# A change to a kernel

A Trainium2 kernel in raw Bass. Each change is traced through the code before it is run; then its result is given, and at the end why.

## The inputs

The reference program's inputs, by name, type and shape:

~~~text
x: float32 [32, 128, 2048]
cond_128: float32 [32, 128]
fside_S_0: float32 [128]
L0_cond_weight: float32 [128, 32, 9]
L0_cond_c_weight: float32 [128, 128]
L1_cond_W0: float32 [128, 128]
L1_cond_b0: float32 [128]
L1_cond_W1: float32 [128, 128]
L1_cond_b1: float32 [128]
L1_cond_W2: float32 [128, 8]
L1_cond_b2: float32 [8]
L1_cond_weight: float32 [8, 128, 128, 1]
L1_cond_bias_k: float32 [8, 128]
L2_cond_W0: float32 [128, 128]
L2_cond_b0: float32 [128]
L2_cond_W1: float32 [128, 128]
L2_cond_b1: float32 [128]
L2_cond_W2: float32 [128, 8]
L2_cond_b2: float32 [8]
L2_cond_weight: float32 [8, 128, 128, 1]
L2_cond_bias_k: float32 [8, 128]
L3_cond_weight: float32 [128, 32, 9]
L3_cond_c_weight: float32 [128, 128]
~~~

## The kernel

This version passes the check below. Parts that the changes do not touch are left out, as marked.

~~~python
from contextlib import ExitStack
import concourse.bass as bass
from concourse import mybir
F32 = mybir.dt.float32
F32R = mybir.dt.float32r
ALU = mybir.AluOpType
ACT = mybir.ActivationFunctionType
AX = mybir.AxisListType
N, C, L = 32, 128, 2048
G = 4
GC = C // G
TAPS, PAD = 9, 4
PH = C // GC
S = L // PH
SHIFTS = TAPS + PH - 1
TURNS = 3 * SHIFTS
K = 8
D = 128
DMA = 16
# ... lines 20 to 25 stand in the diff
        def sb(name, shape, dt=F32):
            return ctx.enter_context(nc.sbuf_tensor(name, shape, dt))
# ... lines 28 to 33 stand in the diff
        y_lo = sb("y_lo", [C, G, S], F32R)
        z_hi = sb("z_hi", [C, PH, S + 2], F32R)
        z_lo = sb("z_lo", [C, PH, S + 2], F32R)
        out_taps = sb("out_taps", [C, G, S])
        out_planes = sb("out_planes", [C, PH, S])
# ... lines 39 to 42 left out
        mix2_wT = sb("mix2_wT", [C, K, C])
# ... lines 44 to 50 left out
        att_tab = sb("att_tab", [C, N, ATT])
        agg = sb("agg", [C, 2, N])
        bias_tab = sb("bias_tab", [C, N, BIAS])
        ident = sb("ident", [C, C])
# ... lines 55 to 72 stand in the diff
        bias_k = [o1[0:K, 1576 + 128 * l:1704 + 128 * l] for l in range(2)]
        hid = [[o1[:, 1832 + 32 * (2 * l + m):1864 + 32 * (2 * l + m)] for m in range(2)] for l in range(2)]
        op = out_planes[:, :, :].rearrange("c p s -> c (p s)")
        ctx_in = [op[:, 288 + 128 * l:416 + 128 * l] for l in range(2)]
        cond_in = op[0:N, 0:128]
        mix2_in = out_taps[:, 0:G // 2, :].rearrange("o g (k i) -> o (g k) i", i=C)
        soft = sb("soft", [N, 64])
# ... lines 80 to 83 left out
        att_inv = [soft[:, 36 + l:37 + l] for l in range(2)]
        attT_sb = sb("attT_sb", [K, 2, N])
        spread = sb("spread", [N, N, 2 * K])
        ps = ctx.enter_context(nc.psum_tensor("ps", [C, 8, 512], F32))
# ... lines 88 to 97 stand in the diff
        bias_k_in = sem("bias_k_in")
        mix1_arrived = sem("mix1_arrived")
        mix2_arrived = sem("mix2_arrived")
# ... lines 101 to 106 stand in the diff
        taps_lo_done = [sem(f"taps_lo_done{l}") for l in range(2)]
        mlp_rows_in = sem("mlp_rows_in")
# ... lines 109 to 115 stand in the diff
        bias_tab_done = sem("bias_tab_done")
        hidden_psum = sem("hidden_psum")
        hidden_done = sem("hidden_done")
# ... lines 119 to 126 left out
        att_tab_done = sem("att_tab_done")
        agg_psum = sem("agg_psum")
        agg_done = sem("agg_done")
        mixed_psum = sem("mixed_psum")
        mixed_step = sem("mixed_step")
        mix2T_psum = sem("mix2T_psum")
        mix2T_done = sem("mix2T_done")
        halo_done = sem("halo_done")
# ... lines 135 to 140 stand in the diff
        y_hi_done = sem("y_hi_done")
        y_lo_done = sem("y_lo_done")
        mats_step = sem("mats_step")
        prod_done = sem("prod_done")
        prod_summed = sem("prod_summed")
# ... lines 146 to 150 left out
        z_lo_done = sem("z_lo_done")
# ... lines 152 to 160 left out
        def wait(eng, s, value):
            if not isinstance(value, int) or value > 0:
                eng.wait_ge(s, value)
        class Step:
            def __init__(self, half, parity):
                self.half, self.parity, self.i = half, parity, 2 * half + parity
            def has(self, d):
                return not isinstance(self.half, int) or 0 <= self.i + d < N
            def at(self, i):
                return isinstance(self.half, int) and self.i == i
            def par(self, d):
# ... lines 172 to 178 stand in the diff
        def prod_at(t, d):
            if t.at(-d):
                return ps[:, 6:7, 384:512]
            return ps[:, bank(t, d - 1):bank(t, d - 1) + G, 0:C]
        def planes(buf, s):
            return buf[:, PH * s.start:PH * s.stop].rearrange("c (s p) -> c p s", p=PH)
        def half(h):
            return slice(h * S // 2, (h + 1) * S // 2)
# ... lines 187 to 189 left out
        def rows(r):
            return slice(GC * r, GC * r + GC)
        @block.sync
# ... lines 193 to 199 stand in the diff
                sp.wait_ge(out_act, 2 * (b + 1))
                sp.wait_ge(out_dve, 2 * (b + 1))
                wait(sp, out_woven, b)
                for g in range(G):
                    sp.dma_start(out_planes[rows(g), :, :], out_taps[:, g, :])\
                      .then_inc(out_relaid, DMA)
            def store(t, d):
                b = t.i + d
                sp.wait_ge(out_woven, b + 1)
                sp.dma_start(out[b], out_sb[t.par(d)][:, :]).then_inc(out_stored[t.par(d)], DMA)
            def spread_mix_w(t, d):
                b = t.i + d
                sp.wait_ge(prod_hi_done, b + 1)
                sp.wait_ge(prod_lo_done, b + 1)
                wait(sp, mix_done, PH * (b - 1))
                for p in range(PH):
                    sp.dma_start(mix_w[t.par(d)][rows(p), :, :, :].rearrange("o g h z -> o g (h z)").bitcast(F32),
# ... lines 217 to 245 stand in the diff
                if g < 2:
                    sp.wait_ge(out_act, 2 * b + g + 1)
                else:
                    sp.wait_ge(out_dve, 2 * b + g - 1)
                if g == 0:
                    sp.wait_ge(out_woven, b)
                sp.dma_start(out_planes[rows(g), :, :], out_taps[:, g, :])\
                  .then_inc(last_relaid[g], DMA)
            for h in range(2):
                sp.wait_ge(last_woven[h], 1)
                sp.dma_start(out[b, :, h * L // 2:(h + 1) * L // 2], out_sb[b % 2][:, h * L // 2:(h + 1) * L // 2])\
                  .then_inc(out_stored[b % 2], DMA)
            sp.wait_ge(out_stored[0], DMA * (N // 2))
# ... lines 259 to 264 stand in the diff
                wait(pool, out_stored[t.par(d)], DMA * t.pair(d))
# ... lines 266 to 283 stand in the diff
                    pool.memset(w[:, TAPS:SHIFTS, :].bitcast(F32), 0.0).then_inc(taps_zeroed, 1)
# ... lines 285 to 309 stand in the diff
                    act.wait_ge(conv0_done, G * b + g + 1)
                    act.activation(y_hi[:, g, :], ps[:, bank(t, 0) + g, :], ACT.Identity,
                                   bias=bias_tab[:, b, g:g + 1]).then_inc(y_hi_done, 1)
            def high_z(t):
                b = t.i
                if t.at(0):
                    act.wait_ge(bias_tab_done, 3)
                for h in range(2):
                    act.wait_ge(mix_done, PH * b + 2 * h + 2)
                    k = bank(t, 0) + 2 * h
                    act.activation(z_hi[:, 2 * h:2 * h + 2, 1:S + 1], ps[:, k:k + 2, :], ACT.Identity,
                                   bias=bias_tab[:, b, 2 * G:BIAS]).then_inc(z_hi_done, 1)
            def evac_out(t, d):
                b = t.i + d
                wait(act, out_relaid, RELAY * b)
                for g in range(2):
                    act.wait_ge(conv3_done, G * b + g + 1)
                    act.activation(out_taps[:, g, :], ps[:, bank(t, d) + g, :], ACT.Identity,
                                   bias=bias_tab[:, b, G + g:G + g + 1]).then_inc(out_act, 1)
            def weave_last(h):
                s = slice(0, S // 2)
                act.activation(out_sb[1][:, 0:L // 2].rearrange("c (s p) -> c p s", p=PH), out_planes[:, :, s],
                               ACT.Copy).then_inc(last_woven[h], 1)
            def taps_high(l, p):
                act.wait_ge(taps_zeroed, 4 * (l + 1))
# ... lines 335 to 337 left out
            def gelus(m):
                act.wait_ge(hidden_psum, m + 1)
                for l in range(2):
                    act.activation(hid[l][m], ps[:, 6, 64 + 32 * (2 * m + l):96 + 32 * (2 * m + l)], ACT.Gelu,
# ... lines 342 to 411 stand in the diff
            act.wait_ge(out_stored[1], DMA * (N // 2 - 1))
            weave_last(0)
        @block.vector
        def _(dve):
# ... lines 416 to 422 stand in the diff
                for g in range(G):
                    dve.wait_ge(y_hi_done, G * b + g + 1)
                    dve.scalar_tensor_tensor(out=y_lo[:, g, :], in0=ps[:, bank(t, 0) + g, :],
                                             scalar=bias_tab[:, b, g:g + 1],
                                             in1=y_hi[:, g, :].bitcast(F32), op0=ALU.add, op1=ALU.subtract)\
                       .then_inc(y_lo_done, 1)
            def low_z(t):
                b = t.i
                for h in range(2):
                    dve.wait_ge(z_hi_done, 2 * b + h + 1)
                    k = bank(t, 0) + 2 * h
                    dve.scalar_tensor_tensor(out=z_lo[:, 2 * h:2 * h + 2, 1:S + 1], in0=ps[:, k:k + 2, :],
                                             scalar=bias_tab[:, b, 2 * G:BIAS],
                                             in1=z_hi[:, 2 * h:2 * h + 2, 1:S + 1].bitcast(F32),
                                             op0=ALU.add, op1=ALU.subtract).then_inc(z_lo_done, 1)
            def evac_out(t, d):
                b = t.i + d
                wait(dve, out_relaid, RELAY * b)
                for g in range(2, G):
                    dve.wait_ge(conv3_done, G * b + g + 1)
                    dve.tensor_scalar(out_taps[:, g, :], ps[:, bank(t, d) + g, :],
                                      bias_tab[:, b, G + g:G + g + 1], None, ALU.add).then_inc(out_dve, 1)
            def mix_matrices(t, d):
# ... lines 446 to 452 stand in the diff
                        if k:
                            dve.wait_ge(mats_step, 2 * K * b + 2 * (k - 1) + l + 1)
                        inputs = [w[:, k, :], (src if k else ident)[:, :]]
# ... lines 456 to 459 left out
                        dve.scalar_tensor_tensor(out=o, in0=inputs[0], scalar=att_tab[:, b, K * l + k:K * l + k + 1],
                                                 in1=inputs[1], op0=ALU.mult, op1=ALU.add).then_inc(mats_step, 1)
            def split_product(t, d):
                b = t.i + d
                dve.wait_ge(prod_done, G * (b + 1))
                wait(dve, mix_w_spread[t.par(d - 1)], RELAY * (t.pair(d - 1) + 1) if not (t.at(-d)) else 0)
                at = prod_at(t, d)
                dve.tensor_reduce(out=prod_sum[:, :], in_=at.rearrange("m r z -> m z r"), axis=AX.X, op=ALU.add)\
                   .then_inc(prod_summed, 1)
                dve.wait_ge(prod_summed, b + 1)
# ... lines 470 to 472 left out
                                  op=ALU.subtract)\
                   .then_inc(prod_lo_done, 1)
# ... lines 475 to 481 stand in the diff
            def taps_low(l, p):
                dve.wait_ge(taps_hi_done[l], p + 1)
                dve.tensor_tensor(out=phase_columns(taps_lo, l, p), in0=taps_raw[l][:, :, :],
                                  in1=phase_columns(taps_hi, l, p).bitcast(F32), op=ALU.subtract)\
# ... lines 486 to 540 stand in the diff
                dve.wait_ge(att_step, 2 * l + 1)
                dve.tensor_scalar(att[l], att_exp[l], att_inv[l], None, ALU.mult).then_inc(att_step, 1)
            dve.wait_ge(att_step, 4)
            dve.tensor_tensor(out=spread[:, :, :],
# ... lines 545 to 582 stand in the diff
            dve.wait_ge(out_stored[1], DMA * (N // 2 - 1))
            dve.tensor_copy(out_sb[1][:, L // 2:L].rearrange("c (s p) -> c p s", p=PH), out_planes[:, :, S // 2:S])\
               .then_inc(last_woven[1], 1)
        @block.tensor
        def _(pe):
            def conv_turns(first_bank, l, hi, lo, done, turns):
                for n in turns:
                    k, d = n // SHIFTS, n % SHIFTS
                    w, a = ((taps_hi[l], hi), (taps_lo[l], hi), (taps_hi[l], lo))[k]
                    for g in range(G):
                        tile = pe.matmul(ps[:, first_bank + g, :], w[rows(g), d, :],
                                         a[rows(g), d % PH, d // PH:d // PH + S], start=(n == 0), stop=(n == TURNS - 1))
                        if n == TURNS - 1:
                            tile.then_inc(done, 1)
            def conv0(t, turns=range(TURNS)):
# ... lines 598 to 603 stand in the diff
                    part = [n for n in turns if (n >= 2 * SHIFTS) == low]
                    if low and part and part[0] == 2 * SHIFTS:
                        pe.wait_ge(x_lo_done, b + 1)
                    conv_turns(bank(t, 0), 0, x_hi[t.par(0)], x_lo[t.par(0)], conv0_done, part)
            def conv3(t, d, turns=range(TURNS)):
# ... lines 609 to 614 stand in the diff
                pe.wait_ge(mats_step, 2 * K * (b + 1))
                at = prod_at(t, d)
                if t.at(-d):
# ... lines 618 to 623 stand in the diff
            def mix(t):
# ... lines 625 to 631 stand in the diff
                    for h, a in ((0, y_hi), (0, y_lo), (1, y_hi)):
                        for p in range(PH):
                            tile = pe.matmul(ps[:, bank(t, 0) + p, :], w[rows(p), g, h, :], a[rows(p), g, :],
# ... lines 635 to 639 left out
            def one(t):
# ... lines 641 to 647 left out
                if t.has(-1):
                    conv3(t, -1, range(mid, TURNS))
                if t.has(0):
# ... lines 651 to 677 stand in the diff
                if m == 0:
                    pe.wait_ge(condT_done, 1)
                else:
                    pe.wait_ge(hidden_done, 2)
                for l in range(2):
                    at = 64 + 32 * (2 * m + l)
                    last = pe.matmul(ps[:, 6, at:at + 32], mlp_w[l][m], condT if m == 0 else hid[l][0],
                                     start=True, stop=True)
                last.then_inc(hidden_psum, 1)
            def logits():
                pe.wait_ge(hidden_done, 4)
                pe.wait_ge(key_w_in, 2 * DMA)
                pe.wait_ge(key_b_in, 2 * DMA)
                for l in range(2):
                    o = ps[0:N, 6, 192 + K * l:192 + K * l + K]
                    pe.matmul(o, hid[l][1], key_w[l], start=True, stop=False)
                    last = pe.matmul(o, ones[0:1, 0:N], key_b[l], start=False, stop=True)
                last.then_inc(logits_psum, 1)
            zero, first = Step(0, 0), Step(0, 1)
# ... lines 697 to 751 stand in the diff
            for t in ALL[2 * LOOP[1]:]:
                one(t)
# ... lines 754 to 776 left out
~~~

## The check

Each version is built for the chip and then run in the instruction-level simulator with its race detector on. The run must end, and the outputs must be finite and agree with the reference within bounds. A version can fail by a data race, a semaphore race, a deadlock, NaN or inf, wrong values, a read of memory that it has not written, or a refusal by the build. The simulator fills memory that was never written with NaN and refuses most reads of bytes that still belong to an earlier tile.

## Change 1, to the kernel above

~~~diff
--- before.py
+++ after.py
@@ -20,6 +20,7 @@
 RELAY = G * DMA
 ATT = 2 * K
 BIAS = 2 * G + 1
+PLANED = 4
 def conditioned_residual_kernel(nc, x, cond, side, conv0_w, ctx0_w, mix1, mix2, conv3_w, ctx3_w, out):
     ctx = ExitStack()
     with ctx:
@@ -28,6 +29,7 @@
         def sem(name):
             return ctx.enter_context(nc.semaphore(name))
         x_in = [sb(f"x_in{i}", [C, L]) for i in range(2)]
+        x_planes = sb("x_planes", [C, PH, S])
         x_hi = [sb(f"x_hi{i}", [C, PH, S + 2], F32R) for i in range(2)]
         x_lo = [sb(f"x_lo{i}", [C, PH, S + 2], F32R) for i in range(2)]
         y_hi = sb("y_hi", [C, G, S], F32R)
@@ -55,18 +57,19 @@
         fold = sb("fold", [C, GC])
         ones = sb("ones", [GC, C])
         o0, o1 = out_sb[0], out_sb[1]
-        mlp_col = sb("mlp_col", [C, N + 4])
+        mlp_col = sb("mlp_col", [C, N + 5])
+        side_col = mlp_col[:, N + 4:N + 5]
         condT = mlp_col[:, 0:N]
         taps_raw = [sb(f"taps_raw{l}", [C, TAPS, GC]) for l in range(2)]
         conv_in = [o0[:, 288 * l:288 * l + GC * TAPS].rearrange("o (c k) -> o c k", k=TAPS) for l in range(2)]
-        side_groups = o0[0:G, 576:576 + GC]
-        side_steps = o0[0:GC, 608:608 + G * N].rearrange("o (g n) -> o g n", g=G)
-        repeat = [o0[0:GC, 736 + C * l:736 + C * l + C] for l in range(2)]
-        mixed_terms = o0[:, 1024:1024 + N * K].rearrange("c (n k) -> c n k", k=K)
+        columns = [o0[:, 576 + C * l:704 + C * l] for l in range(2)]
+        of_group = sb("of_group", [C, G])
+        ctxT = [o1[:, 512 * l:512 * l + C] for l in range(2)]
+        ctx_cols = [o1[:, 512 * l + C:512 * l + 2 * C].rearrange("c (g n) -> c g n", g=G) for l in range(2)]
+        mixed_terms = o0[:, 1024:1024 + N * K].rearrange("c (k n) -> c k n", k=K)
         mixed_sum = o0[:, 1280:1280 + N]
-        ctx_rep = [o1[:, 512 * l:512 * l + 512] for l in range(2)]
         mlp_w = [[o1[:, 1024 + 256 * l + 128 * m:1152 + 256 * l + 128 * m] for m in range(2)] for l in range(2)]
-        mlp_rows = out_planes[0:4, 0, 160:288]
+        mlp_rows = out_planes[0:5, 0, 160:288]
         mlp_b = [[mlp_col[:, N + 2 * l + m:N + 2 * l + m + 1] for m in range(2)] for l in range(2)]
         key_w = [o1[:, 1544 + K * l:1544 + K * l + K] for l in range(2)]
         key_b = [o1[0:1, 1560 + K * l:1560 + K * l + K] for l in range(2)]
@@ -88,10 +91,7 @@
         conv_w_in = [sem(f"conv_w_in{l}") for l in range(2)]
         ctx_w_in = [sem(f"ctx_w_in{l}") for l in range(2)]
         cond_arrived = sem("cond_arrived")
-        side_in = sem("side_in")
-        repeat_done = sem("repeat_done")
-        sideT_psum = sem("sideT_psum")
-        side_steps_done = sem("side_steps_done")
+        columns_done = sem("columns_done")
         hidden_w_in = [sem(f"hidden_w_in{m}") for m in range(2)]
         key_w_in = sem("key_w_in")
         key_b_in = sem("key_b_in")
@@ -101,6 +101,7 @@
         ident_step = sem("ident_step")
         bias_tab_zeroed = sem("bias_tab_zeroed")
         fold_done = sem("fold_done")
+        of_group_done = sem("of_group_done")
         taps_zeroed = sem("taps_zeroed")
         taps_raw_step = [sem(f"taps_raw_step{l}") for l in range(2)]
         taps_hi_done = [sem(f"taps_hi_done{l}") for l in range(2)]
@@ -109,7 +110,9 @@
         condT_psum = sem("condT_psum")
         condT_done = sem("condT_done")
         ctxT_psum = sem("ctxT_psum")
-        ctx_rep_done = sem("ctx_rep_done")
+        ctxT_done = sem("ctxT_done")
+        ctx_psum = sem("ctx_psum")
+        ctx_cols_done = sem("ctx_cols_done")
         gelu_tables = sem("gelu_tables")
         exp_tables = sem("exp_tables")
         bias_psum = sem("bias_psum")
@@ -135,6 +138,7 @@
         x0_halves = [sem(f"x0_half{h}") for h in range(2)]
         x0_high = sem("x0_high")
         x_loaded = [sem(f"x_loaded{i}") for i in range(2)]
+        x_planed = sem("x_planed")
         x_hi_done = sem("x_hi_done")
         x_lo_done = sem("x_lo_done")
         conv0_done = sem("conv0_done")
@@ -172,7 +176,7 @@
                 return (self.parity + d) % 2
             def pair(self, d):
                 return self.half + (self.parity + d) // 2
-        LOOP = (1, (N - 4) // 2)
+        LOOP = (2, (N - 4) // 2)
         ALL = [Step(i // 2, i % 2) for i in range(N + 1)]
         def bank(t, d):
             return G * t.par(d)
@@ -193,7 +197,10 @@
         def _(sp):
             def load_x(t, d):
                 b = t.i + d
-                wait(sp, x_lo_done, b - 1)
+                if isinstance(b, int) and b - 2 < PLANED:
+                    wait(sp, x_lo_done, b - 1)
+                else:
+                    sp.wait_ge(x_planed, b - 1 - PLANED)
                 sp.dma_start(x_in[t.par(d)][:, :], x[b]).then_inc(x_loaded[t.par(d)], DMA)
             def relay_out(t, d):
                 b = t.i + d
@@ -217,29 +224,43 @@
                                  prod[:, :, :].rearrange("m h z -> m (h z)").bitcast(F32))\
                       .then_inc(mix_w_spread[t.par(d)], DMA)
             def one(t):
-                if t.has(-2) and not t.at(N + 1):
+                if t.has(-2):
                     relay_out(t, -2)
-                if t.has(-2) and not t.at(N + 1):
+                if t.has(4):
+                    load_x(t, 4)
+                if t.has(-2):
                     store(t, -2)
                 if t.has(1):
                     spread_mix_w(t, 1)
-                if t.has(4):
-                    load_x(t, 4)
-            sp.dma_start(conv_in[0], conv0_w).then_inc(conv_w_in[0], DMA)
+            def early(t):
+                if t.has(-2):
+                    relay_out(t, -2)
+                    store(t, -2)
+                spread_mix_w(t, 1)
+                load_x(t, 3)
             for h in range(2):
                 sp.dma_start(x_in[0][:, h * L // 2:(h + 1) * L // 2], x[0, :, h * L // 2:(h + 1) * L // 2])\
                   .then_inc(x0_halves[h], DMA)
+            for l, m in enumerate((mix1, mix2)):
+                sp.dma_start(mlp_w[l][0], m[0]).then_inc(hidden_w_in[0], DMA)
+            sp.dma_start(mlp_rows[4:5, :], side.rearrange("(a c) -> a c", a=1)).then_inc(mlp_rows_in, DMA)
+            for l, m in enumerate((mix1, mix2)):
+                sp.dma_start(mlp_w[l][1], m[2]).then_inc(hidden_w_in[1], DMA)
+            for l, w in enumerate((ctx0_w, ctx3_w)):
+                sp.dma_start(ctx_in[l], w).then_inc(ctx_w_in[l], DMA)
             sp.dma_start(conv_in[1], conv3_w).then_inc(conv_w_in[1], DMA)
-            sp.dma_start(x_in[1][:, :], x[1]).then_inc(x_loaded[1], DMA)
             sp.dma_start(mix2_in, mix2[6].rearrange("k o i -> o k i")).then_inc(mix2_arrived, DMA)
             sp.dma_start(mix1_w[:, :, :], mix1[6].rearrange("k o i -> o k i")).then_inc(mix1_arrived, DMA)
+            sp.dma_start(x_in[1][:, :], x[1]).then_inc(x_loaded[1], DMA)
             zero = Step(0, 0)
             load_x(zero, 2)
             spread_mix_w(zero, 0)
+            load_x(zero, 3)
             spread_mix_w(zero, 1)
-            load_x(zero, 3)
-            load_x(zero, 4)
-            for t in ALL[1:]:
+            for t in ALL[1:PLANED]:
+                early(t)
+            load_x(ALL[PLANED - 1], 4)
+            for t in ALL[PLANED:]:
                 one(t)
             b = N - 1
             for g in range(G):
@@ -259,6 +280,12 @@
             sp.wait_ge(out_stored[1], DMA * (N // 2 + 1))
         @block.gpsimd
         def _(pool):
+            def plane_x(t, d):
+                b = t.i + d
+                pool.wait_ge(x_loaded[t.par(d)], DMA * (t.pair(d) + t.par(d)))
+                pool.wait_ge(x_lo_done, b)
+                pool.wait_ge(x_hi_done, b)
+                pool.tensor_copy(x_planes[:, :, :], planes(x_in[t.par(d)], slice(0, S))).then_inc(x_planed, 1)
             def weave_out(t, d):
                 b = t.i + d
                 pool.wait_ge(out_relaid, RELAY * (b + 1))
@@ -266,18 +293,20 @@
                 pool.tensor_copy(out_sb[t.par(d)][:, :].rearrange("c (s p) -> c p s", p=PH), out_planes[:, :, :])\
                     .then_inc(out_woven, 1)
             def one(t):
-                if t.has(-2) and not t.at(N + 1):
+                if t.has(2):
+                    plane_x(t, 2)
+                if t.has(-2):
                     weave_out(t, -2)
+            def early(t):
+                if t.has(-2):
+                    weave_out(t, -2)
+                if t.i + 2 >= PLANED:
+                    plane_x(t, 2)
             pool.memset(ident[:, :], 0.0).then_inc(ident_step, 1)
             pool.wait_ge(ident_step, 1)
             pool.affine_select(out=ident[:, :], in_=ident[:, :], compare_op=ALU.not_equal, fill=1.0, base=0,
                                pattern=[[-1, C]], channel_multiplier=1).then_inc(ident_step, 1)
             pool.memset(ones[:, :], 1.0).then_inc(ident_step, 1)
-            pool.memset(fold[:, :], 0.0).then_inc(fold_done, 1)
-            for g in range(G):
-                pool.wait_ge(fold_done, g + 1)
-                pool.affine_select(out=fold[:, :], in_=fold[:, :], compare_op=ALU.not_equal, fill=1.0, base=-GC * g,
-                                   pattern=[[-1, GC]], channel_multiplier=1).then_inc(fold_done, 1)
             for l in range(2):
                 for w in (taps_hi[l], taps_lo[l]):
                     pool.memset(w[:, 0:PH - 1, :].bitcast(F32), 0.0).then_inc(taps_zeroed, 1)
@@ -285,25 +314,36 @@
                 if l == 0:
                     for buf in x_hi + x_lo + [z_hi, z_lo]:
                         pool.memset(buf[:, :, 0:S + 2:S + 1].bitcast(F32), 0.0).then_inc(halo_done, 1)
-            pool.wait_ge(ident_step, 2)
-            unit = ident[0:GC, 0:GC]
-            pool.tensor_copy(repeat[0].rearrange("r (p o) -> r p o", p=PH),
-                             unit.rearrange("r (a o) -> r a o", a=1).to_broadcast([GC, PH, GC])).then_inc(repeat_done, 1)
-            pool.tensor_copy(repeat[1].rearrange("r (o p) -> r o p", p=PH),
-                             unit.rearrange("r (o a) -> r o a", a=1).to_broadcast([GC, GC, PH])).then_inc(repeat_done, 1)
+                    for n, m in enumerate((mix1, mix2)):
+                        pool.dma_start(key_w[n], m[4]).then_inc(key_w_in, DMA)
+                        pool.dma_start(key_b[n], m[5].rearrange("(a k) -> a k", a=1)).then_inc(key_b_in, DMA)
+            pool.wait_ge(fold_done, 1)
+            pool.tensor_copy(columns[0].rearrange("c (p o) -> c p o", p=PH),
+                             fold[:, :].rearrange("c (a o) -> c a o", a=1).to_broadcast([C, PH, GC]))\
+                .then_inc(columns_done, 1)
+            pool.tensor_copy(columns[1].rearrange("c (o p) -> c o p", p=PH),
+                             fold[:, :].rearrange("c (o a) -> c o a", a=1).to_broadcast([C, GC, PH]))\
+                .then_inc(columns_done, 1)
             pool.memset(bias_tab[:, :, :], 0.0).then_inc(bias_tab_zeroed, 1)
             for l, m in enumerate((mix1, mix2)):
                 pool.dma_start(bias_k[l], m[7]).then_inc(bias_k_in, DMA)
-            for t in ALL:
+            for t in ALL[1:PLANED]:
+                early(t)
+            for t in ALL[PLANED:]:
                 one(t)
         HALOS = 6
         @block.scalar
         def _(act):
             def high_x(t, d):
                 b, p = t.i + d, t.par(d)
-                act.wait_ge(x_loaded[p], DMA * (t.pair(d) + p))
+                if isinstance(b, int) and b < PLANED:
+                    act.wait_ge(x_loaded[p], DMA * (t.pair(d) + p))
+                    src = planes(x_in[p], slice(0, S))
+                else:
+                    act.wait_ge(x_planed, b + 1 - PLANED)
+                    src = x_planes[:, :, :]
                 wait(act, conv0_done, G * (b - 1))
-                act.activation(x_hi[p][:, :, 1:S + 1], planes(x_in[p], slice(0, S)), ACT.Copy).then_inc(x_hi_done, 1)
+                act.activation(x_hi[p][:, :, 1:S + 1], src, ACT.Copy).then_inc(x_hi_done, 1)
             def high_y(t):
                 b = t.i
                 for g in range(G):
@@ -342,70 +382,58 @@
                                    bias=mlp_b[l][m]).then_inc(hidden_done, 1)
             def mix2_transposed(h):
                 act.wait_ge(mix2T_psum, h + 1)
-                act.activation(mix2_wT[:, 4 * h:4 * h + 4, :].rearrange("i k o -> i (k o)"), ps[:, 4, :],
+                act.activation(mix2_wT[:, 4 * h:4 * h + 4, :].rearrange("i k o -> i (k o)"), ps[:, 4 + h, :],
                                ACT.Copy).then_inc(mix2T_done, 1)
             def one(t):
-                if t.has(0) and not t.at(1):
+                if t.has(0):
                     high_y(t)
-                if t.has(2) and not t.at(1):
+                if t.has(2):
                     high_x(t, 2)
                 if t.has(-1):
                     evac_out(t, -1)
-                if t.at(1):
-                    high_x(t, 2)
                 if t.has(0):
                     high_z(t)
+            def early(t):
+                high_y(t)
+                evac_out(t, -1)
+                high_z(t)
+                high_x(t, 2)
+            act.dma_start(conv_in[0], conv0_w).then_inc(conv_w_in[0], DMA)
             act.dma_start(cond_in, cond).then_inc(cond_arrived, DMA)
             for l, m in enumerate((mix1, mix2)):
                 for n in range(2):
                     act.dma_start(mlp_rows[2 * l + n:2 * l + n + 1, :], m[1 + 2 * n].rearrange("(a c) -> a c", a=1))\
                        .then_inc(mlp_rows_in, DMA)
-            for l, m in enumerate((mix1, mix2)):
-                act.dma_start(mlp_w[l][0], m[0]).then_inc(hidden_w_in[0], DMA)
             act.wait_ge(ident_step, 3)
             act.activation(soft[0:1, 40:41], ones[0:1, 0:1], ACT.Gelu).then_inc(gelu_tables, 1)
-            for l, m in enumerate((mix1, mix2)):
-                act.dma_start(mlp_w[l][1], m[2]).then_inc(hidden_w_in[1], DMA)
             for p in range(PH):
                 taps_high(0, p)
-            for l, m in enumerate((mix1, mix2)):
-                act.dma_start(key_w[l], m[4]).then_inc(key_w_in, DMA)
-                act.dma_start(key_b[l], m[5].rearrange("(a k) -> a k", a=1)).then_inc(key_b_in, DMA)
-            def high_x0(h):
-                act.wait_ge(x0_halves[h], DMA)
-                act.activation(x_hi[0][:, :, 1 + half(h).start:1 + half(h).stop], planes(x_in[0], half(h)), ACT.Copy)\
-                   .then_inc((x0_high, x_hi_done)[h], 1)
             act.wait_ge(halo_done, HALOS)
-            high_x0(0)
-            act.dma_start(side_groups, side.rearrange("(g o) -> g o", g=G)).then_inc(side_in, DMA)
-            for l, w in enumerate((ctx0_w, ctx3_w)):
-                act.dma_start(ctx_in[l], w).then_inc(ctx_w_in[l], DMA)
-            high_x0(1)
+            act.wait_ge(x0_halves[0], DMA)
+            act.activation(x_hi[0][:, :, 1:1 + S // 2], planes(x_in[0], half(0)), ACT.Copy).then_inc(x0_high, 1)
             gelus(0)
+            gelus(1)
+            act.activation(soft[0:1, 41:42], ones[0:1, 0:1], ACT.Exp).then_inc(exp_tables, 1)
             for p in range(PH):
                 taps_high(1, p)
-            gelus(1)
-            act.activation(soft[0:1, 41:42], ones[0:1, 0:1], ACT.Exp).then_inc(exp_tables, 1)
             act.wait_ge(max_done, 2)
             for l in range(2):
                 act.activation(att_exp[l], ps[0:N, 6, 192 + K * l:192 + K * l + K], ACT.Exp,
                                bias=att_max[l], accum_out=att_sum[l]).then_inc(exp_done, 1)
+            mix2_transposed(0)
+            mix2_transposed(1)
             act.wait_ge(ctxT_psum, 2)
             for l in range(2):
-                rep = ctx_rep[l].rearrange(("d (g q o) -> d g q o", "d (g o q) -> d g q o")[l], g=G, q=PH)
-                for q in range(PH):
-                    act.activation(rep[:, :, q, :], ps[:, 7, 128 * l:128 * l + 128].rearrange("d (g o) -> d g o", g=G),
-                                   ACT.Copy).then_inc(ctx_rep_done, 1)
-            mix2_transposed(0)
-            mix2_transposed(1)
+                act.activation(ctxT[l], ps[:, 7, 128 * l:128 * l + 128], ACT.Copy).then_inc(ctxT_done, 1)
             zero = Step(0, 0)
             high_x(zero, 1)
             act.wait_ge(bias_tab_done, 2)
             high_y(zero)
+            high_x(zero, 2)
             high_z(zero)
-            high_y(Step(0, 1))
-            high_x(zero, 2)
-            for t in ALL[1:]:
+            for t in ALL[1:PLANED]:
+                early(t)
+            for t in ALL[PLANED:]:
                 one(t)
             for g in range(G):
                 act.wait_ge(last_relaid[g], DMA)
@@ -416,7 +444,9 @@
             def low_x(t, d):
                 b, p = t.i + d, t.par(d)
                 dve.wait_ge(x_hi_done, b + 1)
-                dve.tensor_tensor(out=x_lo[p][:, :, 1:S + 1], in0=planes(x_in[p], slice(0, S)),
+                direct = isinstance(b, int) and b < PLANED
+                dve.tensor_tensor(out=x_lo[p][:, :, 1:S + 1],
+                                  in0=planes(x_in[p], slice(0, S)) if direct else x_planes[:, :, :],
                                   in1=x_hi[p][:, :, 1:S + 1].bitcast(F32), op=ALU.subtract).then_inc(x_lo_done, 1)
             def low_y(t):
                 b = t.i
@@ -446,7 +476,7 @@
                 b = t.i + d
                 wait(dve, prod_done, G * b)
                 for k in range(K):
-                    if b == 0:
+                    if t.at(-d):
                         dve.wait_ge(mix2T_done, 1 + k // 4)
                     for l, (w, mat, acc) in enumerate(((mix1_w, mat1, acc1), (mix2_wT, mat2T, acc2))):
                         src, dst = (acc, mat) if k % 2 else (mat, acc)
@@ -475,7 +505,7 @@
             def turn_taps(l):
                 dve.wait_ge(conv_w_in[l], DMA)
                 dve.transpose(taps_raw[l][:, :, :], conv_in[l].rearrange("o c t -> o t c")).then_inc(taps_raw_step[l], 1)
-                dve.wait_ge(fold_done, 1 + G)
+                dve.wait_ge(fold_done, 1)
                 dve.wait_ge(taps_raw_step[l], 1)
                 dve.tensor_tensor(out=taps_raw[l][:, PAD, :], in0=taps_raw[l][:, PAD, :], in1=fold[:, :], op=ALU.add)\
                    .then_inc(taps_raw_step[l], 1)
@@ -486,55 +516,71 @@
                    .then_inc(taps_lo_done[l], 1)
             def bias_table(l):
                 dve.tensor_copy(bias_tab[:, :, G * l:G * l + G],
-                                ps[:, 7, 256 + 128 * l:384 + 128 * l].rearrange("c (g n) -> c n g", g=G))\
+                                ps[:, 7, 128 * l:128 * l + 128].rearrange("c (g n) -> c n g", g=G))\
                    .then_inc(bias_tab_done, 1)
             def one(t):
-                if t.at(1):
-                    low_y(t)
                 if t.has(1):
                     mix_matrices(t, 1)
-                if t.has(0) and not t.at(1):
+                if t.has(0):
                     low_y(t)
                 if t.has(1):
                     split_product(t, 1)
-                if t.has(2) and not t.at(1):
+                if t.has(2):
                     low_x(t, 2)
                 if t.has(-1):
                     evac_out(t, -1)
-                if t.at(1):
-                    low_x(t, 1)
                 if t.has(0):
                     low_z(t)
+            def early(t):
                 if t.at(1):
-                    low_x(t, 2)
+                    low_y(t)
+                mix_matrices(t, 1)
+                if not t.at(1):
+                    low_y(t)
+                split_product(t, 1)
+                if t.at(1):
+                    evac_out(t, -1)
+                low_x(t, 1)
+                if not t.at(1):
+                    evac_out(t, -1)
+                low_z(t)
             def low_x0(h):
-                dve.wait_ge(halo_done, HALOS)
-                dve.wait_ge((x0_high, x_hi_done)[h], 1)
                 s = slice(1 + half(h).start, 1 + half(h).stop)
                 last = dve.tensor_tensor(out=x_lo[0][:, :, s], in0=planes(x_in[0], half(h)),
                                          in1=x_hi[0][:, :, s].bitcast(F32), op=ALU.subtract)
                 if h == 1:
                     last.then_inc(x_lo_done, 1)
+            def ctx_columns(l):
+                dve.scalar_tensor_tensor(
+                    out=ctx_cols[l],
+                    in0=ps[:, 7, 256 + N * l:256 + N * l + N].rearrange("c (a n) -> c a n", a=1).to_broadcast([C, G, N]),
+                    scalar=side_col,
+                    in1=of_group[:, :].rearrange("c (g a) -> c g a", a=1).to_broadcast([C, G, N]),
+                    op0=ALU.add, op1=ALU.mult).then_inc(ctx_cols_done, 1)
             zero = Step(0, 0)
+            dve.wait_ge(ident_step, 2)
+            dve.tensor_reduce(out=fold[:, :], in_=ident[:, :].rearrange("c (g o) -> c o g", g=G), axis=AX.X, op=ALU.add)\
+               .then_inc(fold_done, 1)
+            dve.tensor_reduce(out=of_group[:, :], in_=ident[:, :].rearrange("c (g o) -> c g o", g=G), axis=AX.X,
+                              op=ALU.add).then_inc(of_group_done, 1)
             turn_taps(0)
+            dve.wait_ge(condT_psum, 2)
+            dve.tensor_copy(mlp_col[:, :], ps[:, 6, 0:N + 5]).then_inc(condT_done, 1)
+            dve.wait_ge(halo_done, HALOS)
+            dve.wait_ge(x0_halves[1], DMA)
+            dve.tensor_copy(x_hi[0][:, :, 1 + S // 2:1 + S], planes(x_in[0], half(1))).then_inc(x_hi_done, 1)
             dve.wait_ge(taps_zeroed, 4)
             for p in range(PH):
                 taps_low(0, p)
-            dve.wait_ge(condT_psum, 2)
-            dve.tensor_copy(mlp_col[:, :], ps[:, 6, 0:N + 4]).then_inc(condT_done, 1)
+            dve.wait_ge(x0_high, 1)
             low_x0(0)
             turn_taps(1)
+            dve.wait_ge(x_hi_done, 1)
             low_x0(1)
-            dve.wait_ge(taps_zeroed, 8)
-            for p in range(PH):
-                taps_low(1, p)
             dve.wait_ge(logits_psum, 1)
             for l in range(2):
                 dve.tensor_reduce(out=att_max[l], in_=ps[0:N, 6, 192 + K * l:192 + K * l + K], axis=AX.X, op=ALU.max,
                                   negate=True).then_inc(max_done, 1)
-            dve.wait_ge(sideT_psum, 1)
-            dve.tensor_copy(side_steps, ps[0:GC, 5, 0:G].rearrange("o (g a) -> o g a", a=1)
-                            .to_broadcast([GC, G, N])).then_inc(side_steps_done, 1)
             for l in range(2):
                 dve.wait_ge(exp_done, l + 1)
                 dve.reciprocal(att_inv[l], att_sum[l]).then_inc(att_step, 1)
@@ -545,38 +591,47 @@
                               in0=soft[:, 16:32].rearrange("n (a k) -> n a k", a=1).to_broadcast([N, N, 2 * K]),
                               in1=ident[0:N, 0:N].rearrange("n (m a) -> n m a", a=1).to_broadcast([N, N, 2 * K]),
                               op=ALU.mult).then_inc(spread_done, 1)
+            dve.wait_ge(taps_zeroed, 8)
+            for p in range(PH):
+                taps_low(1, p)
             dve.wait_ge(attT_psum, 1)
             dve.tensor_copy(attT_sb[:, :, :], ps[0:K, 6, 256:320].rearrange("k (l n) -> k l n", l=2))\
                .then_inc(attT_done, 1)
             dve.wait_ge(att_tab_psum, 1)
-            dve.tensor_copy(att_tab[:, :, :], ps[:, 5, :].rearrange("c (n k) -> c n k", n=N)).then_inc(att_tab_done, 1)
+            dve.tensor_copy(att_tab[:, :, :], ps[:, 4, :].rearrange("c (n k) -> c n k", n=N)).then_inc(att_tab_done, 1)
+            dve.wait_ge(ctx_psum, 1)
+            dve.wait_ge(condT_done, 1)
+            dve.wait_ge(of_group_done, 1)
+            ctx_columns(0)
+            ctx_columns(1)
             dve.wait_ge(att_tab_done, 1)
             dve.wait_ge(mix1_arrived, DMA)
             mix_matrices(zero, 0)
             dve.wait_ge(agg_psum, 1)
             dve.tensor_copy(agg[:, :, :], ps[:, 6, 320:384].rearrange("c (l n) -> c l n", l=2)).then_inc(agg_done, 1)
+            dve.wait_ge(agg_done, 1)
+            dve.tensor_tensor(out=mixed_terms, in0=agg[:, 0:1, :].to_broadcast([C, K, N]),
+                              in1=att_tab[:, :, K:2 * K].rearrange("c n k -> c k n"), op=ALU.mult).then_inc(mixed_step, 1)
+            split_product(zero, 0)
             dve.wait_ge(bias_psum, 1)
             dve.wait_ge(bias_tab_zeroed, 1)
             bias_table(0)
             bias_table(1)
+            dve.tensor_tensor(out=mixed_sum, in0=agg[:, 0, :], in1=agg[:, 1, :], op=ALU.add).then_inc(mixed_step, 1)
+            dve.wait_ge(mixed_step, 2)
             dve.wait_ge(mixed_psum, 1)
-            dve.tensor_tensor(out=mixed_terms, in0=ps[:, 4, 0:N * K].rearrange("c (k n) -> c n k", k=K),
-                              in1=att_tab[:, :, K:2 * K], op=ALU.mult).then_inc(mixed_step, 1)
-            split_product(zero, 0)
-            dve.wait_ge(mixed_step, 1)
-            dve.tensor_reduce(out=mixed_sum, in_=mixed_terms, axis=AX.X, op=ALU.add).then_inc(mixed_step, 1)
-            dve.wait_ge(agg_done, 1)
-            for l in range(2):
-                dve.wait_ge(mixed_step, 2 + l)
-                dve.tensor_tensor(out=mixed_sum if l == 0 else bias_tab[:, 0:N, 2 * G], in0=mixed_sum,
-                                  in1=agg[:, l, :], op=ALU.add).then_inc(mixed_step if l == 0 else bias_tab_done, 1)
-            mix_matrices(zero, 1)
+            dve.tensor_tensor(out=bias_tab[:, 0:N, 2 * G], in0=ps[:, 5, 0:N], in1=mixed_sum, op=ALU.add)\
+               .then_inc(bias_tab_done, 1)
+            low_x(zero, 1)
             dve.wait_ge(bias_tab_done, 3)
             low_y(zero)
+            mix_matrices(zero, 1)
+            low_z(zero)
             split_product(zero, 1)
-            low_x(zero, 1)
-            low_z(zero)
-            for t in ALL[1:]:
+            for t in ALL[1:PLANED]:
+                early(t)
+            low_x(ALL[PLANED - 1], 2)
+            for t in ALL[PLANED:]:
                 one(t)
             for g in range(G):
                 dve.wait_ge(last_relaid[g], DMA)
@@ -598,6 +653,8 @@
                 b = t.i
                 if turns[0] == 0:
                     pe.wait_ge(x_hi_done, b + 1)
+                    if t.at(0):
+                        pe.wait_ge(x0_high, 1)
                     wait(pe, out_act, 2 * (b - 1))
                     wait(pe, out_dve, 2 * (b - 1))
                 for low in (False, True):
@@ -609,6 +666,8 @@
                 b = t.i + d
                 if turns[0] == 0:
                     pe.wait_ge(z_lo_done, 2 * (b + 1))
+                    if t.at(1):
+                        pe.wait_ge(prod_summed, 2)
                 conv_turns(bank(t, d), 1, z_hi, z_lo, conv3_done, turns)
             def product(t, d):
                 b = t.i + d
@@ -618,6 +677,8 @@
                     pe.matmul(at[:, 0, :], mat1[:, :], mat2T[:, :], start=True, stop=True).then_inc(prod_done, G)
                 else:
                     pe.wait_ge(y_lo_done, G * b)
+                    if t.at(0):
+                        pe.wait_ge(z_lo_done, 2)
                     for r in range(G):
                         pe.matmul(at[:, r, :], mat1[rows(r), :], mat2T[rows(r), :], start=True, stop=True)\
                           .then_inc(prod_done, 1)
@@ -625,7 +686,7 @@
                 b, w = t.i, mix_w[t.par(0)]
                 pe.wait_ge(y_lo_done, G * (b + 1))
                 pe.wait_ge(mix_w_spread[t.par(0)], RELAY * (t.half + 1))
-                if t.has(1):
+                if t.has(1) and not t.at(0):
                     pe.wait_ge(prod_summed, b + 2)
                 n = 0
                 for g in range(G):
@@ -651,27 +712,27 @@
                     mix(t)
             def mix2_transposes(h):
                 pe.wait_ge(mix2_arrived, DMA)
-                wait(pe, mix2T_done, h)
                 for k in range(4):
-                    last = pe.transpose(ps[:, 4, 128 * k:128 * k + 128], mix2_in[:, 4 * h + k, :], ident[:, :])
+                    last = pe.transpose(ps[:, 4 + h, 128 * k:128 * k + 128], mix2_in[:, 4 * h + k, :], ident[:, :])
                 last.then_inc(mix2T_psum, 1)
             def mixed_bias():
-                pe.wait_ge(agg_done, 1)
+                pe.wait_ge(mixed_step, 1)
                 pe.wait_ge(mix2T_done, 2)
                 for k in range(K):
-                    last = pe.matmul(ps[:, 4, N * k:N * k + N], mix2_wT[:, k, :], agg[:, 0, :], start=True, stop=True)
+                    last = pe.matmul(ps[:, 5, 0:N], mix2_wT[:, k, :], mixed_terms[:, k, :], start=(k == 0),
+                                     stop=(k == K - 1))
                 last.then_inc(mixed_psum, 1)
+            def contexts():
+                pe.wait_ge(ctxT_done, 2)
+                for l in range(2):
+                    last = pe.matmul(ps[:, 7, 256 + N * l:256 + N * l + N], ctxT[l], condT, start=True, stop=True)
+                last.then_inc(ctx_psum, 1)
             def conv_biases():
-                pe.wait_ge(ctx_rep_done, 2 * PH)
-                pe.wait_ge(repeat_done, 2)
-                pe.wait_ge(side_steps_done, 1)
+                pe.wait_ge(ctx_cols_done, 2)
+                pe.wait_ge(columns_done, 2)
                 for l in range(2):
-                    pe.matmul(ps[:, 7, 256 + 128 * l:384 + 128 * l], repeat[l],
-                              side_steps.rearrange("o g n -> o (g n)"), start=True, stop=False)
-                    for g in range(G):
-                        o = ps[:, 7, 256 + 128 * l + N * g:256 + 128 * l + N * g + N]
-                        last = pe.matmul(o, ctx_rep[l][:, 128 * g:128 * g + 128], condT, start=False,
-                                         stop=(g == G - 1))
+                    last = pe.matmul(ps[:, 7, 128 * l:128 * l + 128], columns[l],
+                                     ctx_cols[l].rearrange("c g n -> c (g n)"), start=True, stop=True)
                 last.then_inc(bias_psum, 1)
             def hidden(m):
                 pe.wait_ge(hidden_w_in[m], 2 * DMA)
@@ -697,55 +758,54 @@
             pe.wait_ge(ident_step, 3)
             pe.wait_ge(cond_arrived, DMA)
             pe.transpose(ps[:, 6, 0:N], cond_in, ident[0:N, 0:N]).then_inc(condT_psum, 1)
-            pe.wait_ge(mlp_rows_in, 4 * DMA)
-            pe.transpose(ps[:, 6, N:N + 4], mlp_rows, ident[0:4, 0:4]).then_inc(condT_psum, 1)
+            pe.wait_ge(mlp_rows_in, 5 * DMA)
+            pe.transpose(ps[:, 6, N:N + 5], mlp_rows, ident[0:5, 0:5]).then_inc(condT_psum, 1)
             hidden(0)
             pe.wait_ge(taps_hi_done[0], PH)
-            conv0(zero, range(4))
+            conv0(zero, range(3))
             hidden(1)
-            conv0(zero, range(4, 9))
+            conv0(zero, range(3, 8))
             logits()
-            pe.wait_ge(side_in, DMA)
-            pe.transpose(ps[0:GC, 5, 0:G], side_groups, ident[0:G, 0:G]).then_inc(sideT_psum, 1)
+            conv0(zero, range(8, SHIFTS))
             for l in range(2):
                 pe.wait_ge(ctx_w_in[l], DMA)
-                pe.transpose(ps[:, 7, 128 * l:128 * l + 128], ctx_in[l], ident[:, :]).then_inc(ctxT_psum, 1)
-            conv0(zero, range(9, SHIFTS))
+                last = pe.transpose(ps[:, 7, 128 * l:128 * l + 128], ctx_in[l], ident[:, :])
+            last.then_inc(ctxT_psum, 2)
+            mix2_transposes(0)
             pe.wait_ge(taps_lo_done[0], PH)
             conv0(zero, range(SHIFTS, 16))
-            mix2_transposes(0)
             pe.wait_ge(att_step, 4)
             for l in range(2):
                 last = pe.transpose(ps[0:K, 6, 256 + N * l:256 + N * l + N], att[l], ident[0:N, 0:N])
             last.then_inc(attT_psum, 1)
             pe.wait_ge(spread_done, 1)
-            pe.wait_ge(side_steps_done, 1)
-            pe.matmul(ps[:, 5, :], ones[0:N, :], spread[:, :, :].rearrange("n m k -> n (m k)"), start=True, stop=True)\
+            pe.wait_ge(mix2T_done, 1)
+            pe.matmul(ps[:, 4, :], ones[0:N, :], spread[:, :, :].rearrange("n m k -> n (m k)"), start=True, stop=True)\
               .then_inc(att_tab_psum, 1)
+            mix2_transposes(1)
             conv0(zero, range(16, 20))
-            mix2_transposes(1)
-            conv0(zero, range(20, 24))
+            contexts()
             pe.wait_ge(attT_done, 1)
             pe.wait_ge(bias_k_in, 2 * DMA)
             for l in range(2):
                 last = pe.matmul(ps[:, 6, 320 + N * l:320 + N * l + N], bias_k[l], attT_sb[:, l, :], start=True,
                                  stop=True)
             last.then_inc(agg_psum, 1)
+            conv0(zero, range(20, 28))
             conv_biases()
-            conv0(zero, range(24, 32))
-            mixed_bias()
+            conv0(zero, range(28, 32))
             product(zero, 0)
             conv0(zero, range(32, TURNS))
-            pe.wait_ge(bias_tab_done, 2)
-            pe.wait_ge(mixed_step, 1)
+            mixed_bias()
+            pe.wait_ge(bias_tab_done, 3)
             pe.wait_ge(prod_summed, 1)
-            conv0(first, range(20))
+            conv0(first, range(22))
+            mix(zero)
+            conv0(first, range(22, TURNS))
             product(zero, 1)
-            conv0(first, range(20, 2 * SHIFTS))
-            mix(zero)
-            conv0(first, range(2 * SHIFTS, TURNS))
             pe.wait_ge(taps_lo_done[1], PH)
-            one(first)
+            for t in ALL[1:2 * LOOP[0]]:
+                one(t)
             with pe.Fori(LOOP[0], LOOP[1]) as half:
                 one(Step(half, 0))
                 one(Step(half, 1))
~~~

### Trace

1. Hunks, in order.
- `PLANED = 4`; new SBUF `x_planes` [128,4,512].
- `mlp_col` to 37 columns with `side_col`; `columns` in `o0` 576:832; `of_group`; `ctxT`, `ctx_cols` in `o1`; `mixed_terms` as k n; `mlp_rows` five rows.
- Semaphores: `columns_done`, `of_group_done`, `ctxT_done`, `ctx_psum`, `ctx_cols_done`, `x_planed` added; the side and repeat ones removed.
- `LOOP = (2, 14)`.
- SP: `load_x` waits on `x_planed` from b=6; `early`; DMAs regrouped.
- Pool: `plane_x`, `early`, key DMAs, `columns` copies; `fold` build removed.
- ACT: `high_x` source; `mix2_transposed` reads bank 4+h; `ctxT` copies; `early`.
- DVE: `low_x` source; `fold`, `of_group` reductions; second half of `x_hi[0]`; `ctx_columns`; `att_tab` from bank 4; mixed bias reworked; `early`.
- PE: extra waits in `conv0`, `conv3`, `product`; `mix(zero)` drops `prod_summed`; `contexts`; `conv_biases` into bank 7, 0:256; `mixed_bias` into bank 5, moved after `product(zero, 0)`.

2. Space and aliases. Growth is about 8 KiB per partition; several tensors are left out, so no total is formed. In `o0`: `conv_in` 0:576, `columns` 576:832, `mixed_terms` 1024:1280, `mixed_sum` 1280:1312. In `o1`: `ctxT` 0:128 and 512:640, `ctx_cols` 128:256 and 640:768, `mlp_w` from 1024. `mlp_rows` at 160:288 lies between `cond_in` 0:128 and `ctx_in` 288:544. All disjoint.

3. Shared counters. `mlp_rows_in` gets four ACT DMAs and one SP DMA; PE waits `5 * DMA` = 80, the full total. `x_hi_done` now has two incrementers. Can ACT's `high_x(zero, 1)` supply value 1? ACT first passes `act.wait_ge(max_done, 2)`, and DVE raises `max_done` only after its own `dve.wait_ge(x_hi_done, 1)`. Value 1 is the DVE copy alone. `conv0(zero)` also waits `x0_high` 1 for the first half.

4. New names before first read. `fold` and `of_group` follow `ident_step` 2. `turn_taps` and the Pool copies wait `fold_done` 1. `ctx_columns` waits `ctx_psum`, `condT_done` (covers `side_col`) and `of_group_done`; it has one PSUM tensor input, which VectorE allows. Pool's `plane_x` and `columns` copies touch SBUF only.

5. `x_planes` pipeline.
- b=4, Pool `early(2)`: `x_loaded[0]` ≥ 16·(2+0) = 32, from loads 2 and 4. `x_planed` becomes 1; ACT `early(2)` waits 4+1−4 = 1.
- b=5: `x_loaded[1]` ≥ 16·(2+1) = 48, from loads 1, 3, 5. `x_lo_done` 5 is `low_x` of batch 4 in DVE `early(3)`, the last reader of `x_planes`.
- b=17: waits `x_lo_done` 17 and `x_hi_done` 17, so batch 16's readers are finished.
- b=31: Step 29, `x_loaded[1]` ≥ 16·(15+1) = 256, sixteen odd loads.
- `load_x`: b=4, 5 wait `x_lo_done` 3, 4 (direct readers of batches 2, 3). b=6 waits `x_planed` 1, b=31 waits 26, the planing of batch 29.
DVE covers batches 1, 2, 3, 4 (`early`), 5, then 6 to 31 in `one`. No batch is skipped or doubled.

6. Cycles in the prologue? ACT's `mix2_transposed(1)` needs PE's `mix2_transposes(1)`, behind `spread_done`, which needs `exp_done`, issued earlier on ACT. `contexts` needs `ctxT_done` 2, next on ACT. `product(zero, 1)` needs `mats_step` 32 and `z_lo_done` 2; DVE issues both before `split_product(zero, 1)`, and `low_z(zero)` needs `mix(zero)`, earlier on PE. SP `one(4)` waits `x_planed` 3 before `store(2)`; Pool planes batch 6 before weaving 2, needing only load 6 and `x_lo_done` 6. Part of PE's `one` and of `taps_high` is left out. The printed lines hold no cycle.

7. Bank 7. Transposes write 0:256; ACT reads after `ctxT_psum` 2; `contexts` writes 256:320 after `ctxT_done` 2; DVE reads after `ctx_psum`; `conv_biases` writes after `ctx_cols_done` 2; `bias_table` reads after `bias_psum`. `conv0(first)` takes banks 4 to 7 after `bias_tab_done` 3 and `prod_summed` 1. Each handover has its wait.

8. Banks 4 and 5. The `att_tab` matmul waits `mix2T_done` 1, ACT's read of bank 4. `mixed_bias` waits `mix2T_done` 2 before writing bank 5, and DVE reads it after `mixed_psum`. The group has `start=(k == 0)` and no other matmul enters bank 5 meanwhile.

9. Banks 0 to 3. `mix(zero)` waits `y_lo_done` 4. `product(zero, 1)` writes banks 0 to 3 after `z_lo_done` 2. `conv3` at step 1 waits `prod_summed` 2 for the reduce that reads them. Closed by the three waits.

10. Bank 6. The `agg` matmuls write 320:384 after `attT_done`. DVE then runs `mix_matrices(zero, 0)`, `dve.wait_ge(agg_psum, 1)`, and `dve.tensor_copy(agg[:, :, :], ps[:, 6, 320:384]...)`, which raises `agg_done`. `product(zero, 0)` writes `ps[:, 6:7, 384:512]` on all 128 partitions. What orders that write against the copy?
- Before the change `mixed_bias()` preceded `product(zero, 0)` and began with `pe.wait_ge(agg_done, 1)`. That wait is removed, and `mixed_bias()` now follows `conv0(zero, range(32, TURNS))`.
- PE's waits between the `agg` matmuls and the product: `x_lo_done` 1 at turn 24, `ctx_cols_done` 2, `columns_done` 2, `mats_step` 16. The DVE ones all come from instructions issued before the `agg` copy.
- The body of `product` is fully printed: `mats_step`, `prod_at`, `if t.at(-d):`, then the matmul directly.
- The copy waits only `agg_psum`; `prod_done` is first waited in `split_product`, after it.
So the sixteenth `mats_step` instruction releases the PE matmul and is followed at once by the DVE read. The Trainium skill, "PSUM — Partial Sum Buffer", states that two engines in one bank and quadrant collide even at disjoint columns, and that the guard must be by bank rather than address. The TensorE write and the VectorE read of bank 6 are unordered on every schedule.

11. Values. `columns[l]` picks o by `fold[c, o]`; `ctx_cols` is (context + side) masked by group, so the product yields channel 32g+o at column (g, n), as `bias_table` reads it. `att_tab` is equal on all partitions, being a matmul with `ones`, so scaling `agg` before `mix2_wT` equals scaling after. `mixed_step` 1 is `mixed_terms`, 2 is `mixed_sum`; the waits match.

12. Forecast. Aliases, counters, the planing pipeline and the arithmetic close on printed lines, and no deadlock appears. One fault remains, in the prologue: `product(zero, 0)` writing bank 6 beside DVE's `agg` copy from bank 6, having lost `pe.wait_ge(agg_done, 1)`. The bytes are disjoint, so the finding depends on the conflict being judged per bank, which the check's list of failures includes. The run is expected to fail with a PSUM bank conflict.

Verdict before the run: it fails with a data race (chance of passing: 14 in 100).

### Result

The version failed with a data race.

~~~text
PsumBankConflict: PSUM bank conflict (core 0): PE WRITE(ps) and the earlier DVE READ(ps) both use PSUM bank 6, partitions 0-31, and nothing orders them: the earlier instruction is DVE instruction #46 and engine PE is only synchronized with DVE instructions through #45.
Prior Instruction I-1677 : DVE TensorCopy wait:S[agg_psum]>=1 out=[dt.float32@agg_set:[[64, 128], [1, 64]]] in=[dt.float32@ps_set+3392:[[4096, 128], [1, 64]]]  update:S[agg_done]++1
Current Instruction I-3671 :  PE Matmult out=[dt.float32@ps_set+3456:[[4096, 128], [1, 128]]] in=[dt.float32@mat2T_set:[[128, 128], [1, 128]], dt.float32@mat1_set:[[128, 128], [1, 128]]] start_tensor_calc=True stop_tensor_calc=True tile_size=(128, 128) tile_position=(0, 0)  update:S[prod_done]+=4
~~~

## Trying a fix

Step 10 found this fault: I-1677, DVE #46, is the `agg` copy from bank 6; I-3671 is the matmul of `product(zero, 0)`; PE knows DVE only through #45. The repair restores `pe.wait_ge(agg_done, 1)` directly before that product, its first point of need.

~~~diff
--- before.py
+++ after.py
@@ -795,4 +795,5 @@
             conv_biases()
             conv0(zero, range(28, 32))
+            pe.wait_ge(agg_done, 1)
             product(zero, 0)
             conv0(zero, range(32, TURNS))
~~~

The copy raises `agg_done`, so the matmul now starts after DVE has read bank 6. No cycle arises: the copy needs `agg_psum`, issued earlier on PE, and `mix_matrices(zero, 0)`, which the product awaits anyway. The other printed handovers of bank 6 keep their waits. What remains is a second fault behind the first, in the reordered `early` steps or in lines left out. Chance of passing: 83 in 100.

The patched version passed the check.

The run confirms that the wait orders the product behind the `agg` copy and that no second fault shows in the check; the patched version was not run on a chip. The patch cures the fault. It gives up only the overlap of that copy with `product(zero, 0)` and the PE work behind it. The wait could also stand in `product`, in the branch `if t.at(-d):`.

## Why change 1 failed

The deciding rule, from the Trainium skill, "PSUM — Partial Sum Buffer", guards PSUM by bank and quadrant, not by address. The wait that opened `mixed_bias()` protected these lines while that call preceded the product. A chip would be harmed too if the two accesses overlap (not run): that page reports `PSUM_COLLISION`, status 1004, and that colliding readers mostly get wrong data, here what lands in `agg`.

The trace in hindsight. The forecast was right, by the right cause; step 10 decided it. Step 12 has a wrong clause that did not move the verdict: it says that the check's list of failures includes a conflict judged per bank, but the list names a data race and no bank conflict; the message settles that disjoint bytes do count. In step 5's list the tag `early` holds for batches 2 to 4; batch 1 is `low_x(zero, 1)`. Step 6 names two of the three waits of `plane_x`; the third, `x_hi_done` 6, is implied by `x_lo_done` 6. Step 2 formed no space total, and step 6 left part of PE's `one` and `taps_high` unseen. Step 11 could not see where `att[l]` lies in `soft`, which fixes the `att_tab` layout. The patched version adds one wait and passes, so in the simulator those places held.

To carry over. When a helper is moved or its opening wait is replaced, list the later instructions of that engine that relied on the wait. For each one that touches PSUM, check that something still orders it against the other engines' reads and writes of the same bank and quadrant, even at disjoint columns.
